# A change to a kernel

A Trainium2 kernel in raw Bass. Each change is traced through the code before it is run; then its result is given, and at the end why.

## The inputs

From the reference program:

~~~python
kernel_name = 'mk_adaln_d1_jaxref_r8_e971c3'
~~~

The reference program's inputs, by name, type and shape:

~~~text
L0_attn_x: float32 [1, 2048, 256]
L0_attn_w_qa: float32 [256, 96]
L0_attn_q_a_norm_w: float32 [96]
L0_attn_w_qb: float32 [96, 3072]
L0_attn_w_kva: float32 [256, 128]
L0_attn_kv_a_norm_w: float32 [64]
L0_attn_w_kvb: float32 [64, 4096]
L0_attn_w_o: float32 [2048, 256]
L0_ffn_w_gate: float32 [256, 8]
L0_ffn_wi_0: float32 [8, 256, 128]
L0_ffn_wi_1: float32 [8, 256, 128]
L0_ffn_wo: float32 [8, 128, 256]
L0_c: float32 [1, 256]
L0_wmod: float32 [256, 1536]
~~~

## The kernel

This version passes the check below. Parts that the changes do not touch are left out, as marked.

~~~python
import math
from contextlib import ExitStack
import numpy as np
import concourse.bass as bass
import concourse.mybir as mybir
F32 = mybir.dt.float32
F32R = mybir.dt.float32r
BF16 = mybir.dt.bfloat16
F16 = mybir.dt.float16
U32 = mybir.dt.uint32
ACT = mybir.ActivationFunctionType
ALU = mybir.AluOpType
AXX = mybir.AxisListType.X
P = 128
S, D = 2048, 256
H, QL, KVL = 16, 96, 64
DN, DR, DV = 128, 64, 128
E, M = 8, 128
NT = S // P
NP = H // 2
KD = D // P
BT = 4
NB = NT // BT
BW = BT * P
SCALE = 1.0 / math.sqrt(DN + DR)
LN_EPS, RMS_EPS = 1e-5, 1e-6
# ... lines 27 to 32 left out
FIRST = []
# ... lines 34 to 37 left out
NC = len(CHUNKS)
FIRST.append(NC)
S_RING, P_RING, PT_RING, MX_RING = 5, 8, 5, 8
# ... lines 41 to 65 left out
    turn, at = divmod(s - FIRST[1], NC)
# ... lines 67 to 81 left out
def adaln_block_kernel(nc, x, w_qa, q_norm, w_qb, w_kva, kv_norm, w_kvb, w_o, w_gate, wi_0, wi_1, wo, c, wmod,
                       cos_t, sin_t, cos_k, sin_k, out):
    stack = ExitStack()
    def sb(scope, name, shape, dt=F32):
        return scope.enter_context(nc.sbuf_tensor(name, shape, dt))
    def sem(name):
        return stack.enter_context(nc.semaphore(name))
    with stack:
        bank = [stack.enter_context(nc.psum_tensor(f"bank{n}", [P, BW], F32)) for n in range(8)]
        lat = sb(stack, "lat", [P, NT, H * KVL])
        w_vo = sb(stack, "w_vo", [P, NP, D])
        rowsum = sb(stack, "rowsum", [P, NT, H + 2, 4])
        ident = sb(stack, "ident", [P, P])
        gates = sb(stack, "gates", [P, 2, D])
        modc = sb(stack, "modc", [P, 4, KD])
        neg_half = sb(stack, "neg_half", [P, 2 * BT])
        turnstile = sb(stack, "turnstile", [P, 1])
# ... lines 99 to 110 left out
        wq_dram = nc.dram_tensor("wq_parts", (2, NP + 1, QL, 3 * P), F32, kind="Internal").ap()
# ... lines 112 to 115 left out
def prepare(nc, sb, sem, k):
    bank, lat, ident, modc, gates, neg_half = k["bank"], k["lat"], k["ident"], k["modc"], k["gates"], k["neg_half"]
    turnstile = k["turnstile"]
    w_vo, wq_dram, values, ident16, mask16 = k["w_vo"], k["wq_dram"], k["values"], k["ident16"], k["mask16"]
    kt = [(k["kt_a_hi"], k["kt_a_lo"]), (k["kt_b_hi"], k["kt_b_lo"]), (k["ql_hi"], k["ql_lo"])]
    with ExitStack() as own:
        flat = lat[:, :, :].rearrange("p t n -> p (t n)")
# ... lines 123 to 130 left out
        xs = sb(own, "xs", [P, NT, D])
# ... lines 132 to 142 left out
        stats = sb(own, "stats", [P, BT, 6])
        mv = sb(own, "mv", [P, BT, 2])
        rstd = sb(own, "rstd", [P, BT])
# ... lines 146 to 151 left out
        xn = xn_place[:, 0:BT * D].rearrange("p (t n) -> p t n", t=BT)
        qn = xn_place[:, BT * D:BT * (D + QL)].rearrange("p (t n) -> p t n", t=BT)
        ht = ht_place.rearrange("p (k n) -> p k n", k=KD)
# ... lines 155 to 178 left out
        for at, hd in ((KVL, 0), (P, 1)):
            moves += [(at, 0, even[:, :, hd], 1.0), (at, 1, odd[:, :, hd], 1.0)]
        for at, hd in ((2 * P, 1), (2 * P + DR, 0)):
# ... lines 182 to 190 left out
        with nc.Block() as block:
# ... lines 192 to 359 left out
            def _(pe):
# ... lines 361 to 388 left out
                for g in range(2):
                    for j in range(8):
                        last = pe.matmul(bank[g][0:QL, j * KVL:j * KVL + KVL], wqb_t[:, 8 * g + j, :], wk_t[:, 8 * g + j, :],
# ... lines 392 to 394 left out
                for n in range(NP // 2):
                    for j in range(4):
                        h = 4 * n + j
                        last = pe.matmul(bank[2 + n][(h % 2) * KVL:(h % 2) * KVL + KVL, (j // 2) * D:(j // 2) * D + D],
# ... lines 399 to 403 left out
                with pe.Fori(0, NB) as b:
                    pe.wait_ge(xn_ok, b * BT + BT)
                    for kd in range(KD):
                        for t in range(BT):
                            last = pe.transpose(bank[kd][:, t * P:t * P + P], xn[:, t, kd * P:kd * P + P], ident[:, :])
                        last.then_inc(xt_mm, 1)
                    pe.wait_ge(ht_ok, b * KD + KD)
                    for t in range(BT):
                        for kd in range(KD):
                            last = pe.matmul(bank[2 + t][:, 0:QL + KVL + DR], ht[:, kd, t * P:t * P + P], wa[:, kd, :],
# ... lines 414 to 416 left out
                    for n, at in enumerate((0, KVL)):
                        for t in range(BT):
                            last = pe.transpose(bank[6 + n][:, t * P:t * P + P], kk[:, t, at:at + P], ident[:, :])
                        last.then_inc(kk_mm, 1)
                    for t in range(BT):
                        last = pe.transpose(bank[0][0:QL, t * P:t * P + P], qn[:, t, :], ident[:, :])
                    last.then_inc(kk_mm, 1)
def attend(nc, sb, sem, k):
    bank, lat, rowsum, ident, wq_dram, values = k["bank"], k["lat"], k["rowsum"], k["ident"], k["wq_dram"], k["values"]
# ... lines 426 to 430 left out
    with ExitStack() as own:
        wq = [sb(own, f"wq_pair_{p}", [QL, 3 * P], F32R) for p in ("hi", "lo")]
# ... lines 433 to 465 left out
        def query_products(pe, g, part, use):
            w = [wq[p][:, part * P:part * P + P] for p in range(2)]
            x = [ql[p][:, g].rearrange("p t n -> p (t n)") for p in range(2)]
            for n, (a, b) in enumerate(((0, 0), (0, 1), (1, 0))):
                last = pe.matmul(bank_of(use)[:, :], w[a], x[b], start=(n == 0), stop=(n == 2))
            last.then_inc(use_done, 1)
        ROT, PLAIN = (slice(DR, P), slice(0, DR)), (slice(0, DR), slice(DR, P))
        def query_cosine(dve, g, part, use):
            at = slice(g * BW, g * BW + BW)
# ... lines 475 to 482 left out
        def query_sum(dve, hd):
            dve.tensor_tensor(out=qf[ROT[hd], hd, :], in0=qf[ROT[hd], hd, :], in1=qs[ROT[hd], :], op=ALU.add).then_inc(q_sum, 1)
        def query_high(act, g, hd, n):
            act.wait_ge(q_sum, n * 2 + (hd + 1))
            act.activation(q_hi[:, g % 2, hd, :], qf[:, hd, :], ACT.Copy).then_inc(q_hi_ok, 1)
        def query_low(pool, g, hd, n):
            pool.wait_ge(q_hi_ok, n * 2 + (hd + 1))
            pool.tensor_tensor(out=q_lo[:, g % 2, hd, :], in0=qf[:, hd, :], in1=q_hi[:, g % 2, hd, :].bitcast(F32),
                               op=ALU.subtract).then_inc(q_lo_ok, 1)
        with nc.Block() as block:
            @block.sync
            def _(sp):
                for part in range(2):
                    sp.dma_start(wq[part][:, :].bitcast(F32), wq_dram[part, 0]).then_inc(wq_in, 16)
                with sp.Fori(0, NP) as hp:
                    sp.wait_ge(use_done, hp * NU + (BASE_USES + USE["q", NG - 2, 2] + 1))
                    for part in range(2):
                        sp.dma_start(wq[part][:, :].bitcast(F32),
                                     wq_dram[part, bass.ds(hp + 1, 1)].rearrange("g p n -> (g p) n")).then_inc(wq_in, 16)
                sp.wait_ge(wq_in, 32 * (NP + 1))
            @block.gpsimd
            def _(pool):
                pool.memset(rowsum[:, :, :, :], 0.0).then_inc(zeroed, 1)
                for hd in range(2):
                    query_low(pool, 0, hd, 0)
                def low_parts(hp, s):
# ... lines 509 to 511 left out
                    pool.tensor_tensor(out=pt_lo[:, s % PT_RING, 0:n], in0=full, in1=cut(full),
                                       op=ALU.subtract).then_inc(low_ok["p"], 1)
# ... lines 514 to 516 left out
                with pool.Fori(0, NP) as hp:
# ... lines 518 to 525 left out
            def _(act):
                act.sem_inc(exp_done, CREDIT)
                act.sem_inc(bank_read["a"], CREDIT)
# ... lines 529 to 534 left out
                def exponentials(hp, s):
# ... lines 536 to 541 left out
                    act.activation(probs[:, s % P_RING, 0:n * P], s_bank[s % S_RING][:, 0:n * P], ACT.Exp,
                                   bias=shift[:, item % MX_RING:item % MX_RING + 1],
                                   accum_out=rowsum[:, i, h, c:c + 1] if hp is None else
                                   rowsum[:, i, bass.ds(hp * 2 + (2 * ahead + h), 1), c]).then_inc(exp_done, 1)
                def evacuate(hp, s):
# ... lines 547 to 549 left out
                    act.activation(pt[:, s % PT_RING, 0:n * P], bank_of(u)[:, 0:n * P], ACT.Copy).then_inc(bank_read["a"], 1)
# ... lines 551 to 563 left out
                with act.Fori(0, NP) as hp:
# ... lines 565 to 576 left out
            def _(dve):
                dve.sem_inc(bank_read["v"], CREDIT)
                dve.sem_inc(sum_read, 1)
# ... lines 580 to 586 left out
                def maximum(hp, item):
                    slot, chunks = item % MX_RING, chunks_of(item)
                    for s in chunks:
# ... lines 590 to 592 left out
                        if len(chunks) > 1:
                            dve.tensor_reduce(out=mx[:, slot, c:c + 1], in_=of, axis=AXX, op=ALU.max).then_inc(chunk_max, 1)
                        else:
                            dve.tensor_reduce(out=nmx[:, slot:slot + 1], in_=of, axis=AXX, op=ALU.max,
                                              negate=True).then_inc(row_max, 1)
                    if len(chunks) > 1:
                        ahead, s = divmod(chunks[-1], NC)
                        dve.wait_ge(chunk_max, count((ahead * len(MANY) + MANY.index(s) + 1), hp, len(MANY)))
                        dve.tensor_reduce(out=nmx[:, slot:slot + 1], in_=mx[:, slot, 0:len(chunks)], axis=AXX, op=ALU.max,
                                          negate=True).then_inc(row_max, 1)
                    dve.wait_ge(row_max, count(item + 1, hp, NI))
                    dve.tensor_scalar(shift[:, slot:slot + 1], nmx[:, slot:slot + 1], P_SHIFT, None, ALU.add).then_inc(max_ok, 1)
                def move(hp, item):
                    for s in chunks_of(item):
# ... lines 607 to 612 left out
                        if low_on_vector(s):
                            wait_read(dve, hp, u)
                            dve.tensor_tensor(out=pt_lo[:, s % PT_RING, 0:n * P], in0=full, in1=cut(full),
                                              op=ALU.subtract).then_inc(low_ok["v"], 1)
# ... lines 617 to 620 left out
                with dve.Fori(0, NP) as hp:
                    for r in ROUNDS:
# ... lines 623 to 631 left out
                        dve.tensor_reduce(out=lat[:, i, bass.ds(hp * (2 * KVL) + h * KVL, KVL)],
                                          in_=o_bank[:, 0:2 * KVL].rearrange("p (a n) -> p n a", a=2), axis=AXX,
                                          op=ALU.add).then_inc(sum_read, 1)
# ... lines 635 to 640 left out
            def _(pe):
                pe.sem_inc(use_done, CREDIT)
                pe.sem_inc(pv_done, CREDIT)
# ... lines 644 to 651 left out
                def scores(hp, item):
# ... lines 653 to 658 left out
                    for s in chunks_of(item):
                        _, c, n = CHUNKS[s % NC]
                        to = s_bank[s % S_RING]
                        cols = max(n * P, 2 * P)
                        at = slice(c * BW, c * BW + cols)
                        keys = [kt_hi[h][:, at], kt_lo[h][:, at]]
                        diagonal = s == chunks_of(item)[-1]
                        pe.wait_ge(exp_done, count(CREDIT + s - S_RING + 1, hp, NC))
                        for m, (a, b) in enumerate(((0, 0), (0, 1), (1, 0))):
                            last = pe.matmul(to[:, 0:cols], q[a], keys[b], start=(m == 0), stop=(m == 2 and not diagonal))
                        if diagonal:
                            last = pe.matmul(to[:, (n - 1) * P:n * P], ident16[:, :], mask16[:, :], start=False, stop=True)
                        last.then_inc(sc_done, 1)
                def transpose(hp, s):
                    u, n = use_of(s), CHUNKS[s % NC][2]
                    pe.wait_ge(exp_done, count(CREDIT + s + 1, hp, NC))
                    if not (hp is None and s < 2):
                        wait_read(pe, hp, u - 2)
                    for j in range(n):
                        last = pe.transpose(bank_of(u)[:, j * P:j * P + P], probs[:, s % P_RING, j * P:j * P + P], ident[:, :])
                    last.then_inc(use_done, 1)
                def weigh(hp, s):
                    item, c, n = CHUNKS[s]
                    e = "v" if low_on_vector(s) else "p"
                    pe.wait_ge(low_ok[e], hp * LOWS[e] + lows(e, s + 1))
                    if s == FIRST[item]:
                        pe.wait_ge(sum_read, hp * NI + (item + 1))
                    for j in range(n):
                        key = 4 * c + j
                        high = cut(pt[:, s % PT_RING, j * P:j * P + P])
                        end = s == FIRST[item + 1] - 1 and j == n - 1
                        pe.matmul(o_bank[:, 0:2 * KVL], high, values[:, key, :], start=(c == 0 and j == 0), stop=False)
                        last = pe.matmul(o_bank[:, 0:KVL], pt_lo[:, s % PT_RING, j * P:j * P + P], values[:, key, 0:KVL],
                                         start=False, stop=end)
                    last.then_inc(pv_done, 1)
# ... lines 694 to 697 left out
                with pe.Fori(0, NP) as hp:
                    for r in ROUNDS:
                        scores(hp, r)
                        new, old = chunks_of(r - 1), chunks_of(r - 2)
                        while new or old:
                            for s in new[:2]:
                                transpose(hp, s)
                            for s in old[:2]:
                                weigh(hp, s)
                            new, old = new[2:], old[2:]
                        for c, part in prep_parts(r):
                            if c == NG - 1 and part == 0:
                                pe.wait_ge(wq_in, hp * 32 + 64)
                            use = USE["q", c, part]
                            wait_read(pe, hp, use - 2)
                            query_products(pe, (c + 1) % NG, part, use)
def cut(a):
# ... lines 715 to 736 stand in the diff
        top = sb(own, "top", [P, BT, 8])
        top_at = sb(own, "top_at", [P, BT, 8], U32)
        top_f = sb(own, "top_f", [P, BT, 2])
        gap = sb(own, "gap", [P, BT])
        ratio = sb(own, "ratio", [P, BT])
# ... lines 742 to 929 stand in the diff
    inv = (np.float32(1.0) / np.float32(10000.0) ** (np.arange(0, DR, 2, dtype=np.float32) / np.float32(DR))).astype(np.float32)
    freqs = np.outer(np.arange(S, dtype=np.float32), inv).astype(np.float32)
    emb = np.concatenate((freqs, freqs), -1)
    return np.cos(emb).astype(np.float32), np.sin(emb).astype(np.float32)
def kernel(**inputs):
    import concourse.bacc as bacc
    from concourse.bass_utils import run_bass_kernel_spmd
    nc = bacc.Bacc("TRN2", target_bir_lowering=False, num_devices=1)
    cos, sin = rotary_tables()
    signs = np.where(np.arange(DR) % 2 == 0, np.float32(-1), np.float32(1))
# ... lines 940 to 944 left out
    out = nc.dram_tensor("out_0", (1, S, D), F32, kind="ExternalOutput").ap()
# ... lines 946 to 948 left out
~~~

## The check

Each version is built for the chip and then run in the instruction-level simulator with its race detector on. The run must end, and the outputs must be finite and agree with the reference within bounds. A version can fail by a data race, a semaphore race, a deadlock, NaN or inf, wrong values, a read of memory that it has not written, or a refusal by the build. The simulator fills memory that was never written with NaN and refuses most reads of bytes that still belong to an earlier tile.

## Change 1, to the kernel above

~~~diff
--- before.py
+++ after.py
@@ -715,22 +715,35 @@
     return a.bitcast(BF16).rearrange("p (n e) -> p n e", e=2)[:, :, 1]
 def experts(nc, sb, sem, k):
     bank, lat, rowsum, ident, gates = k["bank"], k["lat"], k["rowsum"], k["ident"], k["gates"]
-    modc, neg_half, w_vo, turnstile = k["modc"], k["neg_half"], k["w_vo"], k["turnstile"]
+    modc, neg_half, turnstile = k["modc"], k["neg_half"], k["turnstile"]
+    up_bank = ((bank[0], bank[1]), (bank[6], bank[7]))
+    down_bank, front_bank = bank[2:4], bank[4:6]
     with ExitStack() as own:
         xs = sb(own, "xs_again", [P, NT, D])
-        wi = [sb(own, f"wi_{n}", [P, KD, E, M]) for n in range(2)]
-        wo = sb(own, "wo_sb", [P, E, D])
+        w_vo = k["w_vo"]
+        wvo_hi = sb(own, "wvo_hi", [P, NP, D], F32R)
+        wvo_lo = sb(own, "wvo_lo", [P, NP, D], F32R)
+        wi_hi = [sb(own, f"wi_{n}_hi", [P, KD, E, M], F32R) for n in range(2)]
+        wi_lo = [sb(own, f"wi_{n}_lo", [P, KD, E, M], F32R) for n in range(2)]
+        wo_hi = sb(own, "wo_hi", [P, E, D], F32R)
+        wo_lo = sb(own, "wo_lo", [P, E, D], F32R)
+        wo = w_vo
         wg = sb(own, "wg", [P, KD, E])
-        den = sb(own, "den", [P, BT, H])
-        rden = sb(own, "rden", [P, BT, H])
+        rden = sb(own, "rden", [P, NT, H])
         lat_n = sb(own, "lat_n", [P, 2, H, KVL])
-        lat_t = sb(own, "lat_t", [P, 2, NP, P])
-        y = sb(own, "y", [P, BT, D])
+        lat_hi = sb(own, "lat_hi", [P, NP, P], F32R)
+        lat_lo = sb(own, "lat_lo", [P, NP, P], F32R)
         stats = sb(own, "stats2", [P, BT, 6])
         mv = sb(own, "mv2", [P, BT, 2])
         rstd = sb(own, "rstd2", [P, BT])
         xn = sb(own, "xn2", [P, BT, D])
         ht = sb(own, "ht2", [P, KD, BW])
+        ht_hi = sb(own, "ht2_hi", [P, KD, BW], F32R)
+        ht_lo = sb(own, "ht2_lo", [P, KD, BW], F32R)
+        silu = sb(own, "expert_silu", [P, 2, BW])
+        stage = [xn[:, :, :].rearrange("p t (a m) -> p (t a) m", m=M), ht[:, :, :].rearrange("p k (a m) -> p (k a) m", m=M),
+                 silu[:, :, :].rearrange("p k (a m) -> p (k a) m", m=M)]
+        pieces = [(n, kd) for n in range(2) for kd in range(KD)]
         places = sb(own, "places", [P, E], mybir.dt.int32)
         placesf = sb(own, "placesf", [P, E])
         logits = sb(own, "logits", [P, BT, E])
@@ -742,188 +755,355 @@
         total = sb(own, "total", [P, BT])
         first_w = sb(own, "first_w", [P, BT])
         second_w = sb(own, "second_w", [P, BT])
+        route1 = sb(own, "route1", [P, BT, E])
+        route2 = sb(own, "route2", [P, BT, E])
         route = sb(own, "route", [P, BT, E])
-        route2 = sb(own, "route2", [P, BT, E])
-        silu = sb(own, "silu", [P, 2, BW])
-        inner = sb(own, "inner", [P, 2, BW])
-        names = ("x2_in wi_in wo_in wg_in place_i place_f wo_ok den_ok rden_ok latn_ok latt_mm latt_ok att_mm y_ok st2_ok mv2_ok "
-                 "var2_ok rstd2_ok xn2_ok xt2_mm ht2_ok lg_mm lg_ok top_ok at_ok gap_ok ratio_ok tot_ok w1_ok w2_ok topf_ok "
-                 "route_a route_ok up_mm silu_ok inner_ok down_mm down_read out_ok").split()
-        q = {n: sem(n) for n in names}
+        inner = silu
+        inner_hi = sb(own, "inner_hi", [P, 2, BW], F32R)
+        inner_lo = sb(own, "inner_lo", [P, 2, BW], F32R)
+        dma = {n: sem(n) for n in "x2_in wi_in wo_in wg_in out_ok".split()}
+        place_i, place_f = sem("place_i"), sem("place_f")
+        whole_ok, w_hi, w_lo = sem("whole_ok"), sem("w_hi"), sem("w_lo")
+        den_ok, rden_ok, latn_ok = sem("den_ok"), sem("rden_ok"), sem("latn_ok")
+        flipped = sem("flipped")
+        lath_ok, latl_ok = sem("lath_ok"), sem("latl_ok")
+        att_mm, y_ok = sem("att_mm"), sem("y_ok")
+        st2_ok, mv2_ok, var2_ok, rstd2_ok, xn2_ok = (sem(n) for n in ("st2_ok", "mv2_ok", "var2_ok", "rstd2_ok", "xn2_ok"))
+        xt2_mm, ht2_ok, hth_ok, htl_ok = sem("xt2_mm"), sem("ht2_ok"), sem("hth_ok"), sem("htl_ok")
+        lg_mm, lg_ok, top_ok, gap_ok, at_ok, topf_ok = (sem(n) for n in ("lg_mm", "lg_ok", "top_ok", "gap_ok", "at_ok", "topf_ok"))
+        ratio_ok, tot_ok, w1_ok, w2_ok = sem("ratio_ok"), sem("tot_ok"), sem("w1_ok"), sem("w2_ok")
+        routes, route_ok = sem("routes"), sem("route_ok")
+        up_mm = sem("up_mm")
+        silu_ok = sem("silu_ok")
+        inner_ok = sem("inner_ok")
+        inh_ok, inl_ok = sem("inh_ok"), sem("inl_ok")
+        down_mm = sem("down_mm")
+        down_read = sem("down_read")
+        PASSES = ((0, 0), (0, 1), (1, 0))
+        front_tile = {e: e for e in range(BT)}
+        NORM_AT, LOGITS_AT = BT + 1, BT + 2
         with nc.Block() as block:
             @block.sync
             def _(sp):
-                sp.dma_start(xs[:, :, :], k["x"].rearrange("a (t p) d -> p (a t) d", p=P)).then_inc(q["x2_in"], 16)
-                sp.dma_start(wg[:, :, :], k["w_gate"].rearrange("(k p) e -> p k e", p=P)).then_inc(q["wg_in"], 16)
-                sp.dma_start(wo[:, :, :], k["wo"].rearrange("e p d -> p e d")).then_inc(q["wo_in"], 16)
-                for n, w in enumerate(("wi_0", "wi_1")):
-                    for kd in range(KD):
-                        sp.dma_start(wi[n][:, kd], k[w].rearrange("e (k p) m -> k p e m", p=P)[kd]).then_inc(q["wi_in"], 16)
+                sp.dma_start(xs[:, :, :], k["x"].rearrange("a (t p) d -> p (a t) d", p=P)).then_inc(dma["x2_in"], 16)
+                for i, (n, kd) in enumerate(pieces):
+                    if i == len(stage):
+                        sp.wait_ge(w_lo, 1)
+                        sp.dma_start(wo[:, :, :], k["wo"].rearrange("e p d -> p e d")).then_inc(dma["wo_in"], 16)
+                    if i >= len(stage):
+                        sp.wait_ge(w_lo, 2 + i - len(stage))
+                    sp.dma_start(stage[i % len(stage)], k[f"wi_{n}"].rearrange("e (k p) m -> k p e m", p=P)[kd]).then_inc(dma["wi_in"], 16)
+                sp.dma_start(wg[:, :, :], k["w_gate"].rearrange("(k p) e -> p k e", p=P)).then_inc(dma["wg_in"], 16)
                 rows = k["out"].rearrange("a (t p) d -> p (a t) d", p=P)
                 with sp.Fori(0, NB) as b:
-                    sp.wait_ge(q["down_read"], b * (BT * E) + BT * E)
-                    sp.dma_start(rows[:, bass.ds(b * BT, BT), :], y[:, :, :]).then_inc(q["out_ok"], 16)
-                sp.wait_ge(q["out_ok"], 16 * NB)
+                    sp.wait_ge(down_read, b * (BT * E) + (BT + BT * E))
+                    sp.dma_start(rows[:, bass.ds(b * BT, BT), :], xs[:, bass.ds(b * BT, BT), :]).then_inc(dma["out_ok"], 16)
+                sp.wait_ge(dma["out_ok"], 16 * NB)
             @block.gpsimd
             def _(pool):
-                pool.iota(places[:, :], pattern=[[1, E]], base=0, channel_multiplier=0).then_inc(q["place_i"], 1)
-                pool.wait_ge(q["place_i"], 1)
-                pool.tensor_copy(placesf[:, :], places[:, :]).then_inc(q["place_f"], 1)
-                pool.wait_ge(q["wo_in"], 16)
-                for e in range(E):
-                    pool.tensor_tensor(out=wo[:, e, :], in0=wo[:, e, :], in1=gates[:, 1, :], op=ALU.mult).then_inc(q["wo_ok"], 1)
-                with pool.Fori(0, NB) as b:
-                    pool.wait_ge(q["var2_ok"], b + 1)
-                    pool.tensor_tensor(out=rstd[:, :], in0=rstd[:, :], in1=neg_half[:, 0:BT], op=ALU.pow).then_inc(q["rstd2_ok"], 1)
+                pool.iota(places[:, :], pattern=[[1, E]], base=0, channel_multiplier=0).then_inc(place_i, 1)
+                pool.wait_ge(place_i, 1)
+                pool.tensor_copy(placesf[:, :], places[:, :]).then_inc(place_f, 1)
+                pool.wait_ge(rden_ok, 1)
+                with pool.Fori(0, NB) as f:
+                    for t in range(BT):
+                        pool.wait_ge(flipped, f * (2 * BT) + (2 * t + 2))
+                        tile = bass.ds(f * BT + t, 1)
+                        pool.tensor_tensor(out=lat_n[:, t % 2], in0=lat[:, tile, :].rearrange("p a (h n) -> p (a h) n", h=H),
+                                           in1=rden[:, tile, :].rearrange("p a h -> p (a h)").unsqueeze(2).to_broadcast([P, H, KVL]),
+                                           op=ALU.mult).then_inc(latn_ok, 1)
+                    pool.wait_ge(var2_ok, f + 1)
+                    pool.tensor_tensor(out=rstd[:, :], in0=rstd[:, :], in1=neg_half[:, 0:BT], op=ALU.pow).then_inc(rstd2_ok, 1)
             @block.scalar
             def _(act):
-                with act.Fori(0, NB) as b:
-                    for t in range(BT):
-                        for half in range(2):
-                            act.wait_ge(q["latt_mm"], b * 8 + (2 * t + half + 1))
-                            if t >= 2:
-                                act.wait_ge(q["att_mm"], b * BT + (t - 1))
-                            act.activation(lat_t[:, t % 2, 4 * half:4 * half + 4, :],
-                                           bank[half][:, :].rearrange("p (j n) -> p j n", n=P), ACT.Copy).then_inc(q["latt_ok"], 1)
+                def flip_high(f, t, first=False):
+                    if not (first and t == 0):
+                        act.wait_ge(att_mm, f * BT + t)
+                    for half in range(2):
+                        act.wait_ge(flipped, f * (2 * BT) + (4 + 2 * t + half + 1))
+                        act.activation(lat_hi[:, 4 * half:4 * half + 4, :].rearrange("p j n -> p (j n)"),
+                                       front_bank[half][:, :], ACT.Copy).then_inc(lath_ok, 1)
+                def normed(f):
                     for kd in range(KD):
-                        act.wait_ge(q["xt2_mm"], b * KD + (kd + 1))
-                        act.activation(ht[:, kd, :], bank[4 + kd][:, :], ACT.Identity, scale=modc[:, 3, kd:kd + 1],
-                                       bias=modc[:, 2, kd:kd + 1]).then_inc(q["ht2_ok"], 1)
-                    act.wait_ge(q["gap_ok"], b + 1)
-                    act.activation(ratio[:, :], gap[:, :], ACT.Exp).then_inc(q["ratio_ok"], 1)
+                        act.wait_ge(xt2_mm, f * KD + (kd + 1))
+                        act.activation(ht[:, kd, :], front_bank[kd][:, :], ACT.Identity, scale=modc[:, 3, kd:kd + 1],
+                                       bias=modc[:, 2, kd:kd + 1]).then_inc(ht2_ok, 1)
+                def normed_high(f):
+                    act.wait_ge(ht2_ok, f * KD + KD)
+                    for kd in range(KD):
+                        act.activation(ht_hi[:, kd, :], ht[:, kd, :], ACT.Copy).then_inc(hth_ok, 1)
+                def weight_ratio(f):
+                    act.wait_ge(gap_ok, f + 1)
+                    act.activation(ratio[:, :], gap[:, :], ACT.Exp).then_inc(ratio_ok, 1)
+                def expert_silu(b, e):
+                    act.wait_ge(up_mm, b * E + (e + 1))
+                    act.wait_ge(inl_ok, b * E + (e + 1))
+                    act.activation(silu[:, e % 2, :], up_bank[e % 2][0][:, :], ACT.Silu).then_inc(silu_ok, 1)
+                def expert_high(b, e):
+                    act.wait_ge(inner_ok, b * E + (2 + e + 1))
+                    act.wait_ge(down_mm, b * (BT * E) + BT * (e + 1))
+                    act.activation(inner_hi[:, e % 2, :], inner[:, e % 2, :], ACT.Copy).then_inc(inh_ok, 1)
+                def turn(b, last):
+                    f = b + 1
                     for e in range(E):
-                        act.wait_ge(q["up_mm"], b * E + (e + 1))
-                        if e >= 2:
-                            act.wait_ge(q["inner_ok"], b * E + (e - 1))
-                        act.activation(silu[:, e % 2, :], bank[(0, 6)[e % 2]][:, :], ACT.Silu).then_inc(q["silu_ok"], 1)
+                        if e in front_tile and not last:
+                            flip_high(f, front_tile[e])
+                        if e < E - 1:
+                            expert_silu(b, e + 1)
+                            if e == LOGITS_AT and not last:
+                                normed_high(f)
+                            expert_high(b, e + 1)
+                        elif not last:
+                            expert_silu(f, 0)
+                            expert_high(f, 0)
+                            weight_ratio(f)
+                        if e == NORM_AT and not last:
+                            normed(f)
+                act.activation(wvo_hi[:, :, :], w_vo[:, :, :], ACT.Copy).then_inc(w_hi, 1)
+                flip_high(0, 0, True)
+                for i, (n, kd) in enumerate(pieces):
+                    act.wait_ge(dma["wi_in"], 16 * (i + 1))
+                    act.activation(wi_hi[n][:, kd], stage[i % len(stage)], ACT.Copy).then_inc(w_hi, 1)
+                    if i == 1:
+                        flip_high(0, 1, True)
+                flip_high(0, 2, True)
+                act.wait_ge(whole_ok, 1)
+                act.activation(wo_hi[:, :, :], wo[:, :, :], ACT.Copy).then_inc(w_hi, 1)
+                flip_high(0, 3, True)
+                normed(0)
+                normed_high(0)
+                weight_ratio(0)
+                expert_silu(0, 0)
+                expert_high(0, 0)
+                with act.Fori(0, NB - 1) as b:
+                    turn(b, False)
+                turn(NB - 1, True)
             @block.vector
             def _(dve):
-                dve.wait_ge(q["x2_in"], 16)
-                dve.wait_ge(q["place_f"], 1)
-                with dve.Fori(0, NB) as b:
-                    dve.tensor_reduce(out=den[:, :, :], in_=rowsum[:, bass.ds(b * BT, BT), 0:H, :], axis=AXX,
-                                      op=ALU.add).then_inc(q["den_ok"], 1)
-                    dve.wait_ge(q["den_ok"], b + 1)
-                    dve.reciprocal(rden[:, :, :], den[:, :, :]).then_inc(q["rden_ok"], 1)
-                    dve.wait_ge(q["rden_ok"], b + 1)
-                    for t in range(BT):
-                        if t >= 2:
-                            dve.wait_ge(q["latt_mm"], b * 8 + (2 * t - 2))
-                        dve.tensor_tensor(out=lat_n[:, t % 2], in0=lat[:, bass.ds(b * BT + t, 1), :].rearrange(
-                            "p a (h n) -> p (a h) n", h=H), in1=rden[:, t, :].unsqueeze(2).to_broadcast([P, H, KVL]),
-                            op=ALU.mult).then_inc(q["latn_ok"], 1)
-                    with_x = xs[:, bass.ds(b * BT, BT), :]
-                    for t in range(BT):
-                        dve.wait_ge(q["att_mm"], b * BT + (t + 1))
-                        dve.tensor_tensor(out=y[:, t, :], in0=bank[2 + t % 2][:, 0:D], in1=with_x[:, t, :],
-                                          op=ALU.add).then_inc(q["y_ok"], 1)
-                    for t in range(BT):
-                        dve.wait_ge(q["y_ok"], b * BT + (t + 1))
-                        dve.bn_stats(stats[:, t, :], y[:, t, :]).then_inc(q["st2_ok"], 1)
-                    dve.wait_ge(q["st2_ok"], b * BT + BT)
+                def flip_low(f, t, first=False):
+                    if not (first and t == 0):
+                        dve.wait_ge(att_mm, f * BT + t)
+                    for half in range(2):
+                        dve.wait_ge(lath_ok, f * (2 * BT) + (2 * t + half + 1))
+                        hi = lat_hi[:, 4 * half:4 * half + 4, :].rearrange("p j n -> p (j n)")
+                        dve.tensor_tensor(out=lat_lo[:, 4 * half:4 * half + 4, :].rearrange("p j n -> p (j n)"),
+                                          in0=front_bank[half][:, :], in1=hi.bitcast(F32), op=ALU.subtract).then_inc(latl_ok, 1)
+                def add_attention(f, t):
+                    tile = xs[:, bass.ds(f * BT + t, 1), :].rearrange("p a d -> p (a d)")
+                    dve.wait_ge(att_mm, f * BT + (t + 1))
+                    dve.tensor_tensor(out=tile, in0=front_bank[0][:, 0:D], in1=tile, op=ALU.add).then_inc(y_ok, 1)
+                    dve.wait_ge(y_ok, f * BT + (t + 1))
+                    dve.bn_stats(stats[:, t, :], tile).then_inc(st2_ok, 1)
+                def normalise(f):
+                    dve.wait_ge(st2_ok, f * BT + BT)
                     dve.memset(turnstile[:, :], 0.0)
                     for t in range(BT):
-                        dve.bn_aggr(mv[:, t, :], stats[:, t, :]).then_inc(q["mv2_ok"], 1)
-                    dve.wait_ge(q["mv2_ok"], b * BT + BT)
-                    dve.tensor_scalar(rstd[:, :], mv[:, :, 1], LN_EPS, None, ALU.add).then_inc(q["var2_ok"], 1)
-                    dve.wait_ge(q["rstd2_ok"], b + 1)
-                    for t in range(BT):
-                        dve.tensor_scalar(xn[:, t, :], y[:, t, :], mv[:, t, 0:1], rstd[:, t:t + 1], ALU.subtract,
-                                          ALU.mult).then_inc(q["xn2_ok"], 1)
-                    dve.wait_ge(q["lg_mm"], b + 1)
-                    dve.tensor_copy(logits[:, :, :], bank[3][:, 0:BT * E].rearrange("p (t e) -> p t e", e=E)).then_inc(q["lg_ok"], 1)
-                    dve.wait_ge(q["lg_ok"], b + 1)
+                        dve.bn_aggr(mv[:, t, :], stats[:, t, :]).then_inc(mv2_ok, 1)
+                    dve.wait_ge(mv2_ok, f * BT + BT)
+                    dve.tensor_scalar(rstd[:, :], mv[:, :, 1], LN_EPS, None, ALU.add).then_inc(var2_ok, 1)
+                    dve.wait_ge(rstd2_ok, f + 1)
+                    for t in range(BT):
+                        tile = xs[:, bass.ds(f * BT + t, 1), :].rearrange("p a d -> p (a d)")
+                        dve.tensor_scalar(xn[:, t, :], tile, mv[:, t, 0:1], rstd[:, t:t + 1], ALU.subtract,
+                                          ALU.mult).then_inc(xn2_ok, 1)
+                def normed_low(f):
+                    for kd in range(KD):
+                        dve.wait_ge(hth_ok, f * KD + (kd + 1))
+                        dve.tensor_tensor(out=ht_lo[:, kd, :], in0=ht[:, kd, :], in1=ht_hi[:, kd, :].bitcast(F32),
+                                          op=ALU.subtract).then_inc(htl_ok, 1)
+                def choose(f):
+                    dve.wait_ge(lg_mm, f + 1)
+                    dve.tensor_copy(logits[:, :, :], front_bank[0][:, 0:BT * E].rearrange("p (t e) -> p t e", e=E)).then_inc(lg_ok, 1)
+                    dve.wait_ge(lg_ok, f + 1)
                     dve.memset(turnstile[:, :], 0.0)
                     for t in range(BT):
-                        dve.max(top[:, t, :], logits[:, t, :]).then_inc(q["top_ok"], 1)
-                    dve.wait_ge(q["top_ok"], b * BT + BT)
-                    dve.tensor_tensor(out=gap[:, :], in0=top[:, :, 1], in1=top[:, :, 0], op=ALU.subtract).then_inc(q["gap_ok"], 1)
-                    for t in range(BT):
-                        dve.max_index(top_at[:, t, :], top[:, t, :], logits[:, t, :]).then_inc(q["at_ok"], 1)
-                    dve.wait_ge(q["at_ok"], b * BT + BT)
-                    dve.tensor_copy(top_f[:, :, :], top_at[:, :, 0:2]).then_inc(q["topf_ok"], 1)
-                    dve.wait_ge(q["ratio_ok"], b + 1)
-                    dve.tensor_scalar(total[:, :], ratio[:, :], 1.0, None, ALU.add).then_inc(q["tot_ok"], 1)
-                    dve.wait_ge(q["tot_ok"], b + 1)
-                    dve.reciprocal(first_w[:, :], total[:, :]).then_inc(q["w1_ok"], 1)
-                    dve.wait_ge(q["w1_ok"], b + 1)
-                    dve.tensor_tensor(out=second_w[:, :], in0=ratio[:, :], in1=first_w[:, :], op=ALU.mult).then_inc(q["w2_ok"], 1)
-                    dve.wait_ge(q["topf_ok"], b + 1)
-                    dve.wait_ge(q["w2_ok"], b + 1)
-                    for t in range(BT):
-                        for n, (to, w) in enumerate(((route, first_w), (route2, second_w))):
+                        dve.max(top[:, t, :], logits[:, t, :]).then_inc(top_ok, 1)
+                    dve.wait_ge(top_ok, f * BT + BT)
+                    dve.tensor_tensor(out=gap[:, :], in0=top[:, :, 1], in1=top[:, :, 0], op=ALU.subtract).then_inc(gap_ok, 1)
+                    for t in range(BT):
+                        dve.max_index(top_at[:, t, :], top[:, t, :], logits[:, t, :]).then_inc(at_ok, 1)
+                    dve.wait_ge(at_ok, f * BT + BT)
+                    dve.tensor_copy(top_f[:, :, :], top_at[:, :, 0:2]).then_inc(topf_ok, 1)
+                def weigh(f):
+                    dve.wait_ge(ratio_ok, f + 1)
+                    dve.tensor_scalar(total[:, :], ratio[:, :], 1.0, None, ALU.add).then_inc(tot_ok, 1)
+                    dve.wait_ge(tot_ok, f + 1)
+                    dve.reciprocal(first_w[:, :], total[:, :]).then_inc(w1_ok, 1)
+                    dve.wait_ge(w1_ok, f + 1)
+                    dve.tensor_tensor(out=second_w[:, :], in0=ratio[:, :], in1=first_w[:, :], op=ALU.mult).then_inc(w2_ok, 1)
+                    dve.wait_ge(topf_ok, f + 1)
+                    dve.wait_ge(w2_ok, f + 1)
+                    for t in range(BT):
+                        for n, (to, w) in enumerate(((route1, first_w), (route2, second_w))):
                             dve.tensor_scalar(to[:, t, :], placesf[:, :], top_f[:, t, n:n + 1], w[:, t:t + 1], ALU.is_equal,
-                                              ALU.mult).then_inc(q["route_a"], 1)
-                    dve.wait_ge(q["route_a"], b * (2 * BT) + 2 * BT)
-                    dve.tensor_tensor(out=route[:, :, :], in0=route[:, :, :], in1=route2[:, :, :], op=ALU.add).then_inc(q["route_ok"], 1)
-                    dve.wait_ge(q["route_ok"], b + 1)
+                                              ALU.mult).then_inc(routes, 1)
+                    dve.wait_ge(routes, f * (2 * BT) + 2 * BT)
+                    dve.tensor_tensor(out=route[:, :, :], in0=route1[:, :, :], in1=route2[:, :, :], op=ALU.add).then_inc(route_ok, 1)
+                def expert_inner(b, e):
+                    dve.wait_ge(silu_ok, b * E + (e + 1))
+                    dve.tensor_tensor(out=inner[:, e % 2, :], in0=silu[:, e % 2, :], in1=up_bank[e % 2][1][:, :],
+                                      op=ALU.mult).then_inc(inner_ok, 1)
+                def expert_low(b, e):
+                    dve.wait_ge(inh_ok, b * E + (e + 1))
+                    dve.tensor_tensor(out=inner_lo[:, e % 2, :], in0=inner[:, e % 2, :], in1=inner_hi[:, e % 2, :].bitcast(F32),
+                                      op=ALU.subtract).then_inc(inl_ok, 1)
+                def expert_add(b, e):
+                    for t in range(BT):
+                        tile = xs[:, bass.ds(b * BT + t, 1), :].rearrange("p a d -> p (a d)")
+                        dve.wait_ge(down_mm, b * (BT * E) + (2 * BT + BT * e + t + 1))
+                        dve.scalar_tensor_tensor(out=tile, in0=down_bank[t // 2][:, (t % 2) * D:(t % 2) * D + D],
+                                                 scalar=route[:, t, e:e + 1], in1=tile, op0=ALU.mult,
+                                                 op1=ALU.add).then_inc(down_read, 1)
+                def turn(b, last):
+                    f = b + 1
+                    dve.wait_ge(route_ok, f)
                     for e in range(E):
-                        dve.wait_ge(q["silu_ok"], b * E + (e + 1))
-                        dve.tensor_tensor(out=inner[:, e % 2, :], in0=silu[:, e % 2, :], in1=bank[(1, 7)[e % 2]][:, :],
-                                          op=ALU.mult).then_inc(q["inner_ok"], 1)
-                        for t in range(BT):
-                            dve.wait_ge(q["down_mm"], b * (BT * E) + (BT * e + t + 1))
-                            dve.scalar_tensor_tensor(out=y[:, t, :], in0=bank[2 + t][:, 0:D], scalar=route[:, t, e:e + 1],
-                                                     in1=y[:, t, :], op0=ALU.mult, op1=ALU.add).then_inc(q["down_read"], 1)
-                    dve.wait_ge(q["out_ok"], b * 16 + 16)
+                        if e in front_tile and not last:
+                            flip_low(f, front_tile[e])
+                        if e < E - 1:
+                            expert_inner(b, e + 1)
+                            if e == LOGITS_AT and not last:
+                                normed_low(f)
+                            expert_low(b, e + 1)
+                        elif not last:
+                            expert_inner(f, 0)
+                            expert_low(f, 0)
+                        if e in front_tile and not last:
+                            add_attention(f, front_tile[e])
+                        expert_add(b, e)
+                        if e == NORM_AT - 1 and not last:
+                            normalise(f)
+                        if e == LOGITS_AT and not last:
+                            choose(f)
+                    if not last:
+                        weigh(f)
+                dve.sem_inc(inner_ok, 2)
+                dve.sem_inc(inl_ok, 2)
+                dve.sem_inc(down_read, BT)
+                dve.tensor_reduce(out=rden[:, :, :], in_=rowsum[:, :, 0:H, :], axis=AXX, op=ALU.add).then_inc(den_ok, 1)
+                dve.wait_ge(den_ok, 1)
+                dve.reciprocal(rden[:, :, :], rden[:, :, :]).then_inc(rden_ok, 1)
+                dve.wait_ge(w_hi, 1)
+                dve.tensor_tensor(out=wvo_lo[:, :, :], in0=w_vo[:, :, :], in1=wvo_hi[:, :, :].bitcast(F32),
+                                  op=ALU.subtract).then_inc(w_lo, 1)
+                flip_low(0, 0, True)
+                dve.wait_ge(dma["wo_in"], 16)
+                dve.tensor_tensor(out=wo[:, :, :], in0=wo[:, :, :],
+                                  in1=gates[:, 1:2, :].to_broadcast([P, E, D]), op=ALU.mult).then_inc(whole_ok, 1)
+                dve.wait_ge(dma["x2_in"], 16)
+                add_attention(0, 0)
+                for n in range(2):
+                    flip_low(0, n + 1, True)
+                    for kd in range(KD):
+                        i = pieces.index((n, kd))
+                        dve.wait_ge(w_hi, 2 + i)
+                        dve.tensor_tensor(out=wi_lo[n][:, kd], in0=stage[i % len(stage)], in1=wi_hi[n][:, kd].bitcast(F32),
+                                          op=ALU.subtract).then_inc(w_lo, 1)
+                    add_attention(0, n + 1)
+                dve.wait_ge(w_hi, 6)
+                dve.tensor_tensor(out=wo_lo[:, :, :], in0=wo[:, :, :], in1=wo_hi[:, :, :].bitcast(F32),
+                                  op=ALU.subtract).then_inc(w_lo, 1)
+                flip_low(0, 3, True)
+                add_attention(0, 3)
+                normalise(0)
+                normed_low(0)
+                dve.wait_ge(place_f, 1)
+                choose(0)
+                expert_inner(0, 0)
+                expert_low(0, 0)
+                weigh(0)
+                with dve.Fori(0, NB - 1) as b:
+                    turn(b, False)
+                turn(NB - 1, True)
             @block.tensor
             def _(pe):
-                pe.wait_ge(q["wg_in"], 16)
-                pe.wait_ge(q["wi_in"], 16 * 2 * KD)
-                pe.wait_ge(q["wo_ok"], E)
-                with pe.Fori(0, NB) as b:
-                    def flip(t):
-                        pe.wait_ge(q["latn_ok"], b * BT + (t + 1))
-                        flat = lat_n[:, t % 2].rearrange("p h n -> p (h n)")
-                        for half in range(2):
-                            if t >= 1:
-                                pe.wait_ge(q["latt_ok"], b * 8 + (2 * t - 1 + half))
-                            for j in range(4):
-                                at = (4 * half + j) * P
-                                last = pe.transpose(bank[half][:, j * P:j * P + P], flat[:, at:at + P], ident[:, :])
-                            last.then_inc(q["latt_mm"], 1)
-                    def project(t):
-                        pe.wait_ge(q["latt_ok"], b * 8 + (2 * t + 2))
-                        if t >= 2:
-                            pe.wait_ge(q["y_ok"], b * BT + (t - 1))
-                        for g in range(NP):
-                            last = pe.matmul(bank[2 + t % 2][:, 0:D], lat_t[:, t % 2, g, :], w_vo[:, g, :], start=(g == 0),
-                                             stop=(g == NP - 1))
-                        last.then_inc(q["att_mm"], 1)
-                    for t in range(BT):
-                        flip(t)
-                        project(t)
-                    pe.wait_ge(q["xn2_ok"], b * BT + BT)
+                def flip(f, t):
+                    pe.wait_ge(latn_ok, f * BT + (t + 1))
+                    if t > 0:
+                        pe.wait_ge(y_ok, f * BT + t)
+                    flat = lat_n[:, t % 2].rearrange("p h n -> p (h n)")
+                    for half in range(2):
+                        for j in range(4):
+                            at = (4 * half + j) * P
+                            last = pe.transpose(front_bank[half][:, j * P:j * P + P], flat[:, at:at + P], ident[:, :])
+                        last.then_inc(flipped, 1)
+                def project(f, t):
+                    pe.wait_ge(lath_ok, f * (2 * BT) + (2 * t + 2))
+                    pe.wait_ge(latl_ok, f * (2 * BT) + (2 * t + 2))
+                    for g in range(NP):
+                        for a, w in PASSES:
+                            last = pe.matmul(front_bank[0][:, 0:D], (lat_hi, lat_lo)[a][:, g, :], (wvo_hi, wvo_lo)[w][:, g, :],
+                                             start=(g == 0 and a == w), stop=(g == NP - 1 and a == 1))
+                    last.then_inc(att_mm, 1)
+                def flip_normed(f):
+                    pe.wait_ge(xn2_ok, f * BT + BT)
                     for kd in range(KD):
                         for t in range(BT):
-                            last = pe.transpose(bank[4 + kd][:, t * P:t * P + P], xn[:, t, kd * P:kd * P + P], ident[:, :])
-                        last.then_inc(q["xt2_mm"], 1)
-                    pe.wait_ge(q["ht2_ok"], b * KD + KD)
+                            last = pe.transpose(front_bank[kd][:, t * P:t * P + P], xn[:, t, kd * P:kd * P + P], ident[:, :])
+                        last.then_inc(xt2_mm, 1)
+                def gate(f):
+                    pe.wait_ge(ht2_ok, f * KD + KD)
                     for t in range(BT):
                         for kd in range(KD):
-                            last = pe.matmul(bank[3][:, t * E:t * E + E], ht[:, kd, t * P:t * P + P], wg[:, kd, :],
+                            last = pe.matmul(front_bank[0][:, t * E:t * E + E], ht[:, kd, t * P:t * P + P], wg[:, kd, :],
                                              start=(kd == 0), stop=(kd == KD - 1))
-                    last.then_inc(q["lg_mm"], 1)
-                    def up(e):
-                        if e >= 2:
-                            pe.wait_ge(q["inner_ok"], b * E + (e - 1))
-                        for n in range(2):
-                            for kd in range(KD):
-                                last = pe.matmul(bank[((0, 6)[e % 2], (1, 7)[e % 2])[n]][:, :], wi[n][:, kd, e, :], ht[:, kd, :],
-                                                 start=(kd == 0), stop=(kd == KD - 1))
-                        last.then_inc(q["up_mm"], 1)
-                    up(0)
+                    last.then_inc(lg_mm, 1)
+                def up(b, e):
+                    if e == 0:
+                        pe.wait_ge(hth_ok, b * KD + KD)
+                        pe.wait_ge(htl_ok, b * KD + KD)
+                    pe.wait_ge(inner_ok, b * E + (e + 1))
+                    for n in range(2):
+                        for kd in range(KD):
+                            for w, x in PASSES:
+                                last = pe.matmul(up_bank[e % 2][n][:, :], (wi_hi, wi_lo)[w][n][:, kd, e, :],
+                                                 (ht_hi, ht_lo)[x][:, kd, :], start=(kd == 0 and w == x),
+                                                 stop=(kd == KD - 1 and w == 1))
+                    last.then_inc(up_mm, 1)
+                def down(b, e):
+                    pe.wait_ge(inh_ok, b * E + (e + 1))
+                    pe.wait_ge(inl_ok, b * E + (2 + e + 1))
+                    for t in range(BT):
+                        if t % 2 == 0:
+                            pe.wait_ge(down_read, b * (BT * E) + (BT * e + t + 2))
+                        to = down_bank[t // 2][:, (t % 2) * D:(t % 2) * D + D]
+                        for a, w in PASSES:
+                            last = pe.matmul(to, (inner_hi, inner_lo)[a][:, e % 2, t * P:t * P + P], (wo_hi, wo_lo)[w][:, e, :],
+                                             start=(a == w), stop=(a == 1))
+                        last.then_inc(down_mm, 1)
+                def turn(b, last):
+                    f = b + 1
                     for e in range(E):
-                        if e + 1 < E:
-                            up(e + 1)
-                        pe.wait_ge(q["inner_ok"], b * E + (e + 1))
-                        for t in range(BT):
-                            if e >= 1:
-                                pe.wait_ge(q["down_read"], b * (BT * E) + (BT * (e - 1) + t + 1))
-                            else:
-                                pe.wait_ge(q["lg_ok"], b + 1)
-                            pe.matmul(bank[2 + t][:, 0:D], inner[:, e % 2, t * P:t * P + P], wo[:, e, :], start=True,
-                                      stop=True).then_inc(q["down_mm"], 1)
+                        if e in front_tile and not last:
+                            if front_tile[e] == 0:
+                                pe.wait_ge(lg_ok, f)
+                            flip(f, front_tile[e])
+                        if e < E - 1:
+                            up(b, e + 1)
+                        elif not last:
+                            up(f, 0)
+                        if e in front_tile and not last:
+                            project(f, front_tile[e])
+                        if e == NORM_AT and not last:
+                            flip_normed(f)
+                        if e == LOGITS_AT and not last:
+                            gate(f)
+                        down(b, e)
+                pe.sem_inc(flipped, 4)
+                pe.sem_inc(down_mm, 2 * BT)
+                for t in range(BT):
+                    flip(0, t)
+                    if t == 0:
+                        pe.wait_ge(w_lo, 1)
+                    project(0, t)
+                flip_normed(0)
+                pe.wait_ge(dma["wg_in"], 16)
+                gate(0)
+                pe.wait_ge(w_lo, 2 + 2 * KD)
+                up(0, 0)
+                with pe.Fori(0, NB - 1) as b:
+                    turn(b, False)
+                turn(NB - 1, True)
 NAMES = ["L0_attn_x", "L0_attn_w_qa", "L0_attn_q_a_norm_w", "L0_attn_w_qb", "L0_attn_w_kva", "L0_attn_kv_a_norm_w",
          "L0_attn_w_kvb", "L0_attn_w_o", "L0_ffn_w_gate", "L0_ffn_wi_0", "L0_ffn_wi_1", "L0_ffn_wo", "L0_c", "L0_wmod"]
 def rotary_tables():
~~~

### Trace

1. The hunks, in order.
 - Bank map: `up_bank` is banks 0/1 and 6/7, `down_bank` is 2 and 3, `front_bank` is 4 and 5.
 - Buffers: hi/lo F32R copies of w_vo, wi, wo, lat_t, ht and inner. `wo = w_vo`, `inner = silu`, and `stage` is made of xn, ht and silu. `y` goes and xs is updated in place.
 - Semaphores: new names, with credits on `flipped` 4, `down_mm` 8, `inner_ok` 2, `inl_ok` 2 and `down_read` 4.
 - sync: staged weight loads, and output from xs.
 - gpsimd: takes over lat_n. The gate multiply moves to vector.
 - scalar, vector, tensor: a software pipeline with `turn(b, last)`. The front of block f=b+1 is interleaved with the experts of block b.

2. Space. Printed outer tensors: lat 65536, w_vo 8192, rowsum 4608, ident 512, gates 2048, small ones 68, together 80964 bytes. The new scope: xs 16384, wvo 16384, wi 32768, wo 16384, wg 64, rden 1024, lat_n 8192, lat hi/lo 8192, stats/mv/rstd 144, xn 4096, ht 4096, ht hi/lo 8192, silu 4096, inner hi/lo 8192, small routing tensors 944, together 129152. The sum is 210116, against about 208 KiB. Lines 99-110 are left out, so about 2,700 bytes of room is only what the printed lines show.

3. Aliased wo. Could the DMA into w_vo overtake its readers? Scalar reads it for wvo_hi (`w_hi` 1), vector waits `w_hi` 1 and writes wvo_lo (`w_lo` 1), and sync waits `w_lo, 1`. Shapes [128,8,256] match. Vector then waits `wo_in` 16, multiplies by gates, and scalar waits `whole_ok`. Closed.

4. Stage shapes: xn [4,256], ht [2,512] and silu [2,512] each become [8,128], as a wi piece is. Piece 3 reuses xn after `w_lo` 2, which is piece 0's low part, and scalar's read precedes that through `w_hi` 2. `w_lo` ends at 1+4+1=6, and tensor waits 2+2*2=6. `w_hi` also ends at 6. Counts agree.

5. Arrival of the pieces. Sync issues pieces 0, 1 and 2 with no wait between them, all adding 16 to `wi_in`. Scalar uses `act.wait_ge(dma["wi_in"], 16 * (i + 1))`. The Trainium skill's DMA page says that two in-flight DMAs sharing a semaphore can meet such a wait before the first has landed, because up to 16 engines finish independently. The old code waited for the full `16 * 2 * KD`. Here the wait for 16 can be met by increments of pieces 1 and 2 while xn is still being filled. No printed line closes it. This is an exposure on some schedules, as a semaphore race and through it a data race.

6. lat_n slots. Credit 4 lets gpsimd fill t=0 (needs 2) and t=1 (needs 4). t=2 needs 6, so tile 0 is flipped, and t=3 needs 8. For f=1, t=0 needs 10 = 4+6, so tile 2 is out of slot 0. Closed by `flipped`.

7. front_bank. Flip t≥1 waits `y_ok` f*4+t, so bank 4's sum has been read. Bank 5's readers are covered by project's waits on lath_ok and latl_ok. Project overwrites bank 4 after both. flip_normed waits xn2_ok, which follows every y_ok of the block. Gate waits ht2_ok for both kd. The next block's flip 0 waits `lg_ok` f. Scalar reads a half first, and vector reads the same half only after lath_ok. Every pair of engines is separated by whole bank here.

8. lat_hi reuse: scalar waits att_mm f*4+t before tile t, so project t-1 is over, and vector waits the same before lat_lo. That att_mm wait also comes after flip_low t-1, since project waited for latl_ok. Holds.

9. up banks. up(b,e) waits inner_ok b*8+e+1, with credit 2. At e=2 the value 3 means one real inner, expert 0, has read banks 0/1. silu was read from bank 0 before that. At b=1, e=0 the value 9 means 7 real, so expert 6 is read. Correct.

10. silu/inner alias. expert_silu waits inl_ok b*8+e+1: at e=2 the value 3 is one real low, so slot 0 is free. expert_high waits down_mm 4(e+1): at e=2 the value 12 less 8 is 4, so down(0) is over and inner_hi slot 0 is free. inner_lo follows through inh_ok. Sound.

11. ht_hi and ht_lo for f are written at e=6, after scalar saw up_mm b*8+8 and vector saw silu_ok b*8+8, so no up of block b reads them still. up(f,0) waits hth_ok and htl_ok. Closed.

12. down_bank. Tiles 0 and 1 share bank 2, tiles 2 and 3 share bank 3. Tensor waits at even t: `down_read` 4e+t+2. At e=1, t=0 the value 6 less 4 is 2, so both tiles of bank 2 are read before it is rewritten. At t=2 the value 8 gives 4. Thus reads before the next writes are kept apart by bank. The start of tile 1 clears bits only, and tile 0's group is finished, so its data stay.

13. The other direction. Does the vector engine read bank 2 while tensor still writes it? `expert_add` at t=0, e=0, b=0 waits down_mm 8+0+1=9, which is tile 0's increment alone. Tensor has no wait at t=1: after `last.then_inc(down_mm, 1)` for tile 0 it issues three matmuls into bank[2][:, 256:512]. Vector's scalar_tensor_tensor reads bank[2][:, 0:256] meanwhile, on all 128 partitions. The PSUM page says a TensorE write and a VectorE read in one bank and quadrant at once raise a collision, disjoint columns included. Does a wait on `down_read` separate them? At t=1 none is made. The old code gave each tile its own bank, `bank[2 + t]`. Tiles 2 and 3 in bank 3 repeat it, for every expert and block. Nothing orders these accesses.

14. Output. Sync waits down_read b*32+36: credit 4 plus 32 real, so the tiles of xs are final. Later blocks touch other tiles. The final wait of 64 counts four DMAs in full. Closed.

15. choose(f) and weigh(f) come after or between expert adds. route itself is rewritten only in weigh, after add(b,7) and weigh's own wait for `routes`, and the next turn waits route_ok f. Scalar's weight_ratio waits gap_ok. No cycle: scalar does silu(f,0) and high(f,0) before the ratio, and vector does inner and low(f,0) before weigh.

16. Weighing. Deadlock and wrong counts are not found. Two exposures stand: the shared wi_in waits, possible on some schedules, and the unordered write of tile t+1 against the read of tile t in one PSUM bank, present in every expert on every schedule. The second is the firmer one, and a partial landing under the first is also a data race. The forecast is a data race in the form of a PSUM bank conflict between down's second tile and expert_add's first. A semaphore race on wi_in is the nearest alternative.

Verdict before the run: it fails with a data race (chance of passing: 27 in 100).

### Result

The version failed with a semaphore race.

~~~text
SemaphoreRace: Activation (I-5694) waits for semaphore $161 wi_in >= 16, which can be met by SP (I-5561) (incremented it to 16) and also by SP (I-5563) (incremented it to 48): on hardware the wait may pass after either.
~~~

## Trying a fix

Step 5 found it: the Activation wait for `wi_in >= 16` is piece 0's, and SP's unwaited loads, up to 48, share that semaphore. Here each piece gets its own count. Step 13's separate PSUM exposure is also mended, by making `expert_add` wait for both tiles of a bank.

~~~diff
--- before.py
+++ after.py
@@ -762,5 +762,6 @@
         inner_hi = sb(own, "inner_hi", [P, 2, BW], F32R)
         inner_lo = sb(own, "inner_lo", [P, 2, BW], F32R)
-        dma = {n: sem(n) for n in "x2_in wi_in wo_in wg_in out_ok".split()}
+        dma = {n: sem(n) for n in "x2_in wo_in wg_in out_ok".split()}
+        wi_in = [sem(f"wi_in_{i}") for i in range(len(pieces))]
         place_i, place_f = sem("place_i"), sem("place_f")
         whole_ok, w_hi, w_lo = sem("whole_ok"), sem("w_hi"), sem("w_lo")
@@ -793,5 +794,5 @@
                     if i >= len(stage):
                         sp.wait_ge(w_lo, 2 + i - len(stage))
-                    sp.dma_start(stage[i % len(stage)], k[f"wi_{n}"].rearrange("e (k p) m -> k p e m", p=P)[kd]).then_inc(dma["wi_in"], 16)
+                    sp.dma_start(stage[i % len(stage)], k[f"wi_{n}"].rearrange("e (k p) m -> k p e m", p=P)[kd]).then_inc(wi_in[i], 16)
                 sp.dma_start(wg[:, :, :], k["w_gate"].rearrange("(k p) e -> p k e", p=P)).then_inc(dma["wg_in"], 16)
                 rows = k["out"].rearrange("a (t p) d -> p (a t) d", p=P)
@@ -863,5 +864,5 @@
                 flip_high(0, 0, True)
                 for i, (n, kd) in enumerate(pieces):
-                    act.wait_ge(dma["wi_in"], 16 * (i + 1))
+                    act.wait_ge(wi_in[i], 16)
                     act.activation(wi_hi[n][:, kd], stage[i % len(stage)], ACT.Copy).then_inc(w_hi, 1)
                     if i == 1:
@@ -951,5 +952,5 @@
                     for t in range(BT):
                         tile = xs[:, bass.ds(b * BT + t, 1), :].rearrange("p a d -> p (a d)")
-                        dve.wait_ge(down_mm, b * (BT * E) + (2 * BT + BT * e + t + 1))
+                        dve.wait_ge(down_mm, b * (BT * E) + (2 * BT + BT * e + 2 * (t // 2) + 2))
                         dve.scalar_tensor_tensor(out=tile, in0=down_bank[t // 2][:, (t % 2) * D:(t % 2) * D + D],
                                                  scalar=route[:, t, e:e + 1], in1=tile, op0=ALU.mult,
~~~

Each piece's wait for 16 can now be met only by its own DMA. The pair wait ends tensor's writes to a bank before vector reads it; `down` needs only earlier reads, so no cycle arises. Three more semaphores are used in all, and no SBUF. The remaining doubt is a fault hidden behind the early message, in the pipeline's many counts or the left-out lines. Chance of passing: 82 in 100.

The patched version passed the check.

The pass confirms that separate semaphores end the `wi_in` race, and the patched version was not run on a chip. They cure the fault and keep the three loads in flight together. The pair wait in `expert_add` was not tested alone, so step 13's bank conflict stays reasoned and unproven by a run. It gives up vector reading a bank's first tile while tensor writes its second.

## Why change 1 failed

An increment that a wait did not count, and that could meet the wait in place of a counted one, is safe only when it is ordered after the wait, or after the increments that the wait counted. Pieces 1 and 2 are ordered after neither as far as piece 0's wait goes. Before the change, tensor's one wait asked for 64, the sum of all four transfers, which no partial set reaches. The Trainium skill's DMA page reports stale partitions on trn2 from this pattern.

The trace in hindsight. Step 16 misranked step 5's race: "possible on some schedules", below the bank conflict "in every expert on every schedule". The checker needs only increments that could meet one wait, not a bad timing. Step 16's forecast of a data race was wrong: the run reports a semaphore race, which step 16 had put second. The printed order points the same way: scalar's first `wi_in` wait stands in the prologue, ahead of `expert_silu(0, 0)`, and `down(0, 0)` needs that expert's inner halves.

Step 13 is sound as an ordering gap: the wait for 9 covers tile 0 alone while tensor goes on to tile 1 in bank 2. What holds on every schedule is the missing order; the overlap itself depends on timing. The failing run reported `wi_in` and said nothing of this gap, and no run had the gap without the `wi_in` race. In the patched version the first waits become 10 for tiles 0 and 1, and 12 for tiles 2 and 3.

To carry over. When a wait asks for less than the sum of the increments on its semaphore, check that each increment it does not count is ordered after the wait, or after the increments that it counts. If one is ordered after neither and could meet the wait in place of a counted one, the wait is a semaphore race, whatever the timing, and should not be ranked below a conflict met later.
